# Reordering of the attention pipeline's instruction streams on the tensor, scalar and vector engines, with finer score signalling and a rebalanced key copy

A Trainium2 kernel in raw Bass, reviewed for correctness before it was run.

## The reference

~~~python
import numpy as np
import jax
import jax.numpy as jnp
def _softmax(x, axis=-1):
    return jax.nn.softmax(x, axis=axis)
def _gelu(x):
    return jax.nn.gelu(x, approximate=True)
def _silu(x):
    return jax.nn.silu(x)
def _sigmoid(x):
    return jax.nn.sigmoid(x)
def _layernorm(x, axis=-1, eps=1e-05):
    m = jnp.mean(x, axis=axis, keepdims=True)
    v = jnp.var(x, axis=axis, keepdims=True)
    return (x - m) / jnp.sqrt(v + eps)
def _scatter_add(tgt, idx, src, axis=0):
    return tgt.at[idx].add(src)
def _segment_sum(src, seg, n):
    return jax.ops.segment_sum(src, seg, n)
kernel_name = 'mk_early_fusion_d1_tok_img1024_r4_230333'
def setup_inputs(seed: int=0):
    np.random.seed(seed)
    _w = jnp.asarray
    def _rec_inputs():
        import jax
        import jax.numpy as jnp
        _rk = jax.random.key(seed)
        x = -0.00016672 + 0.999947 * jax.random.normal(jax.random.fold_in(_rk, 1), (64, 3, 96, 96), jnp.float32)
        txt = 0.00180885 + 1.15405 * jax.random.normal(jax.random.fold_in(_rk, 2), (64, 32, 256), jnp.float32)
        return (x, txt)
    x, txt = _rec_inputs()
    def _L0_tok_setup():
        import jax, jax.numpy as jnp
        import numpy as np
        B, C, H, W = (64, 3, 96, 96)
        P = 16
        HP, WP = (H // P, W // P)
        N = HP * WP
        F = C * P * P
        D = 256
        key = jax.random.key(seed)
        k1, k2, k3, k4, k5 = jax.random.split(key, 5)
        data = jax.random.normal(k1, (B, C, H, W), dtype=jnp.float32)
        lim = 1.0 / np.sqrt(F)
        W_lin = jax.random.uniform(k2, (D, F), minval=-lim, maxval=lim, dtype=jnp.float32)
        b_lin = jax.random.uniform(k3, (D,), minval=-lim, maxval=lim, dtype=jnp.float32)
        class_token = jax.random.normal(k4, (1, 1, D), dtype=jnp.float32)
        position_embeddings = jax.random.normal(k5, (1, N + 1, D), dtype=jnp.float32)
        return {'data': data, 'W_lin': W_lin, 'b_lin': b_lin, 'class_token': class_token, 'position_embeddings': position_embeddings}
    _L0_tok_all = _L0_tok_setup()
    _L0_tok_in = {k: v for k, v in _L0_tok_all.items() if k in ('W_lin', 'b_lin', 'class_token', 'position_embeddings')}
    del _L0_tok_all
    def _L0_attn_setup():
        import jax, jax.numpy as jnp
        import numpy as np
        import math
        D_MODEL = 256
        N_HEADS = 16
        Q_PROJ = D_MODEL // 4
        KV_PROJ = D_MODEL // 4
        DH = D_MODEL // N_HEADS
        LN_EPS = 1e-05
        def _layernorm(x, gamma, beta):
            mu = jnp.mean(x, axis=-1, keepdims=True)
            var = jnp.mean(jnp.square(x - mu), axis=-1, keepdims=True)
            return (x - mu) * jax.lax.rsqrt(var + LN_EPS) * gamma + beta
        key = jax.random.key(seed)
        ks = jax.random.split(key, 7)
        B, S = (2, 512)
        x = jax.random.normal(ks[0], (B, S, D_MODEL), dtype=jnp.float32)
        W_dq = 0.01 * jax.random.normal(ks[1], (D_MODEL, Q_PROJ), dtype=jnp.float32)
        W_uq = 0.01 * jax.random.normal(ks[2], (Q_PROJ, D_MODEL), dtype=jnp.float32)
        W_dkv = 0.01 * jax.random.normal(ks[3], (D_MODEL, KV_PROJ), dtype=jnp.float32)
        W_ukv = 0.01 * jax.random.normal(ks[4], (KV_PROJ, 2 * D_MODEL), dtype=jnp.float32)
        W_o = 0.01 * jax.random.normal(ks[5], (D_MODEL, D_MODEL), dtype=jnp.float32)
        return {'x': x, 'W_dq': W_dq, 'W_uq': W_uq, 'q_ln_g': jnp.ones((Q_PROJ,), jnp.float32), 'q_ln_b': jnp.zeros((Q_PROJ,), jnp.float32), 'W_dkv': W_dkv, 'W_ukv': W_ukv, 'kv_ln_g': jnp.ones((KV_PROJ,), jnp.float32), 'kv_ln_b': jnp.zeros((KV_PROJ,), jnp.float32), 'W_o': W_o}
    _L0_attn_all = _L0_attn_setup()
    _L0_attn_in = {k: v for k, v in _L0_attn_all.items() if k in ('W_dq', 'W_uq', 'q_ln_g', 'q_ln_b', 'W_dkv', 'W_ukv', 'kv_ln_g', 'kv_ln_b', 'W_o')}
    del _L0_attn_all
    def _L0_ffn_setup():
        import jax, jax.numpy as jnp
        import numpy as np
        TOP_K = 2
        key = jax.random.key(seed)
        k1, k2, k3, k4 = jax.random.split(key, 4)
        B, T, D, H, E = (2, 512, 256, 512, 8)
        x = jax.random.normal(k1, (B, T, D), dtype=jnp.float32)
        w12 = jax.random.normal(k2, (E, 2 * H, D), dtype=jnp.float32) * D ** (-0.5)
        w3 = jax.random.normal(k3, (E, D, H), dtype=jnp.float32) * H ** (-0.5)
        gate_w = jax.random.normal(k4, (E, D), dtype=jnp.float32) * D ** (-0.5)
        return {'x': x, 'w12': w12, 'w3': w3, 'gate_w': gate_w}
    _L0_ffn_all = _L0_ffn_setup()
    _L0_ffn_in = {k: v for k, v in _L0_ffn_all.items() if k in ('w12', 'w3', 'gate_w')}
    del _L0_ffn_all
    return {'x': x, 'txt': txt, 'L0_tok_W_lin': _L0_tok_in['W_lin'], 'L0_tok_b_lin': _L0_tok_in['b_lin'], 'L0_tok_class_token': _L0_tok_in['class_token'], 'L0_tok_position_embeddings': _L0_tok_in['position_embeddings'], 'L0_attn_W_dq': _L0_attn_in['W_dq'], 'L0_attn_W_uq': _L0_attn_in['W_uq'], 'L0_attn_q_ln_g': _L0_attn_in['q_ln_g'], 'L0_attn_q_ln_b': _L0_attn_in['q_ln_b'], 'L0_attn_W_dkv': _L0_attn_in['W_dkv'], 'L0_attn_W_ukv': _L0_attn_in['W_ukv'], 'L0_attn_kv_ln_g': _L0_attn_in['kv_ln_g'], 'L0_attn_kv_ln_b': _L0_attn_in['kv_ln_b'], 'L0_attn_W_o': _L0_attn_in['W_o'], 'L0_ffn_w12': _L0_ffn_in['w12'], 'L0_ffn_w3': _L0_ffn_in['w3'], 'L0_ffn_gate_w': _L0_ffn_in['gate_w']}
def reference(x, txt, L0_tok_W_lin, L0_tok_b_lin, L0_tok_class_token, L0_tok_position_embeddings, L0_attn_W_dq, L0_attn_W_uq, L0_attn_q_ln_g, L0_attn_q_ln_b, L0_attn_W_dkv, L0_attn_W_ukv, L0_attn_kv_ln_g, L0_attn_kv_ln_b, L0_attn_W_o, L0_ffn_w12, L0_ffn_w3, L0_ffn_gate_w):
    import jax
    import jax.numpy as jnp
    def _L0_tok_ref(data, W_lin, b_lin, class_token, position_embeddings):
        import jax, jax.numpy as jnp
        import numpy as np
        B, C, H, W = (64, 3, 96, 96)
        P = 16
        HP, WP = (H // P, W // P)
        N = HP * WP
        F = C * P * P
        D = 256
        b = data.shape[0]
        x = data.reshape(b, C, HP, P, WP, P)
        x = x.transpose(0, 2, 4, 1, 3, 5).reshape(b, N, F)
        x = jnp.einsum('bnf,df->bnd', x, W_lin) + b_lin
        cls = jnp.broadcast_to(class_token, (b, 1, D))
        out = jnp.concatenate([cls, x], axis=1) + position_embeddings
        return out
    def _L0_attn_ref(x, W_dq, W_uq, q_ln_g, q_ln_b, W_dkv, W_ukv, kv_ln_g, kv_ln_b, W_o):
        import jax, jax.numpy as jnp
        import numpy as np
        import math
        D_MODEL = 256
        N_HEADS = 16
        Q_PROJ = D_MODEL // 4
        KV_PROJ = D_MODEL // 4
        DH = D_MODEL // N_HEADS
        LN_EPS = 1e-05
        def _layernorm(x, gamma, beta):
            mu = jnp.mean(x, axis=-1, keepdims=True)
            var = jnp.mean(jnp.square(x - mu), axis=-1, keepdims=True)
            return (x - mu) * jax.lax.rsqrt(var + LN_EPS) * gamma + beta
        B, S, D = x.shape
        cq = _layernorm(x @ W_dq, q_ln_g, q_ln_b)
        Q = cq @ W_uq
        ckv = _layernorm(x @ W_dkv, kv_ln_g, kv_ln_b)
        KV = ckv @ W_ukv
        K, V = (KV[..., :D], KV[..., D:])
        q = Q.reshape(B, S, N_HEADS, DH)
        k = K.reshape(B, S, N_HEADS, DH)
        v = V.reshape(B, S, N_HEADS, DH)
        scores = jnp.einsum('bqhd,bkhd->bhqk', q, k) / math.sqrt(float(DH))
        mask = jnp.tril(jnp.ones((S, S), dtype=scores.dtype))
        scores = scores * mask
        scores = jnp.where(scores == 0, -jnp.inf, scores)
        attn = jax.nn.softmax(scores, axis=-1)
        out = jnp.einsum('bhqk,bkhd->bqhd', attn, v).reshape(B, S, D)
        return out @ W_o.T
    def _L0_ffn_ref(x, w12, w3, gate_w):
        import jax, jax.numpy as jnp
        import numpy as np
        TOP_K = 2
        E = gate_w.shape[0]
        H = w3.shape[-1]
        scores = jnp.einsum('btd,ed->bte', x, gate_w)
        topk_scores, topk_idx = jax.lax.top_k(scores, TOP_K)
        topk_probs = jax.nn.softmax(topk_scores, axis=-1)
        total_probs = jnp.sum(jax.nn.one_hot(topk_idx, E, dtype=topk_probs.dtype) * topk_probs[..., None], axis=-2)
        h12 = jnp.einsum('btd,ehd->bteh', x, w12)
        h1, h2 = (h12[..., :H], h12[..., H:])
        hidden = jax.nn.silu(h1) * h2
        expert_out = jnp.einsum('bteh,edh->bted', hidden, w3)
        y = jnp.sum(total_probs[..., None] * expert_out, axis=-2)
        return y
    h = _L0_tok_ref(x, L0_tok_W_lin, L0_tok_b_lin, L0_tok_class_token, L0_tok_position_embeddings)
    h = jnp.concatenate([h, txt], axis=1)
    h = h + _L0_attn_ref(_layernorm(h, axis=-1), L0_attn_W_dq, L0_attn_W_uq, L0_attn_q_ln_g, L0_attn_q_ln_b, L0_attn_W_dkv, L0_attn_W_ukv, L0_attn_kv_ln_g, L0_attn_kv_ln_b, L0_attn_W_o)
    h = h + _L0_ffn_ref(_layernorm(h, axis=-1), L0_ffn_w12, L0_ffn_w3, L0_ffn_gate_w)
    return h
_drawn_inputs = setup_inputs
def setup_inputs(seed=0):
    import zlib
    import numpy as np
    out = dict(_drawn_inputs(seed))
    spreads = {'L0_attn_q_ln_g': (1.0, 0.6),
     'L0_attn_q_ln_b': (0.0, 0.8),
     'L0_attn_kv_ln_g': (1.0, 0.6),
     'L0_attn_kv_ln_b': (0.0, 0.8)}
    factors = {'L0_attn_W_dq': 8.0,
     'L0_attn_W_uq': 8.0,
     'L0_attn_W_dkv': 5.381,
     'L0_attn_W_ukv': 4.059,
     'L0_attn_W_o': 4.355}
    for name, (base, spread) in spreads.items():
        noise = np.random.default_rng([zlib.crc32(name.encode()), seed]).standard_normal(out[name].shape)
        drawn = base * np.exp(spread * noise) if base else spread * noise
        out[name] = jnp.asarray(drawn.astype(out[name].dtype))
    for name, factor in factors.items():
        out[name] = (out[name] * factor).astype(out[name].dtype)
    return out
~~~

## The kernel before

This version passed the check below.

Parts that the change does not touch are left out, as marked.

~~~python
import concourse.bass as bass
from concourse import mybir
from contextlib import ExitStack
P = 128
BATCH, IMG, TXT = 64, 36, 32
S = 1 + IMG + TXT
TOKENS = BATCH * S
TOKEN_TILES = -(-TOKENS // P)
PADDED = TOKEN_TILES * P
D = 256
F = 768
FK = F // P
DK = D // P
IMG_TOKENS = BATCH * IMG
PER_TILE = P // IMG
EMB = PER_TILE * IMG
IMG_TILES = -(-BATCH // PER_TILE)
HEADS, DH = 16, 16
GROUPS = 4
UNITS = HEADS // GROUPS
PAIR = 2 * S
PROJ = D // 4
E = 8
TOP = 2
HID = 512
HK = HID // P
TILES = (TOKENS * TOP - E) // P + E
SLOTS = TILES * P
REC = D + 4
REC_ID, REC_SLOT, REC_P1, REC_P2 = D, D + 1, D + 2, D + 3
OUT_ROWS = TOKENS + P
EPS = 1e-5
MASKED = -1e30
def build(nc, patches, txt, w_lin, b_lin, cls, pos, w_down, gamma, beta, w_uq, w_ukv, w_o, w12, w3, gate, out):
    fp32 = mybir.dt.float32
    i32 = mybir.dt.int32
    ALU = mybir.AluOpType
    ACT = mybir.ActivationFunctionType
    AX = mybir.AxisListType
    h_rows = nc.dram_tensor("h_rows", [PADDED, D], fp32, kind="Internal").ap()
    slot_rows = nc.dram_tensor("slot_rows", [SLOTS, REC], fp32, kind="Internal").ap()
    ctx = ExitStack()
    with ctx:
        sems = {}
        def sem(name):
            sems[name] = ctx.enter_context(nc.semaphore(name))
            return sems[name]
        def sb(stack, name, shape, dt=fp32):
            return stack.enter_context(nc.sbuf_tensor(name, shape, dt))
        def ps(stack, name, shape, dt=fp32):
            return stack.enter_context(nc.psum_tensor(name, shape, dt))
# ... lines 52 to 58 left out
def until_gate(nc, sb, ps, sem, env):
    with ExitStack() as ctx:
        w_down_sb = sb(ctx, "w_down_sb", [P, DK, P])
        gamma_sb = sb(ctx, "gamma_sb", [P, 1])
        beta_sb = sb(ctx, "beta_sb", [P, 1])
        w_qk = [sb(ctx, f"w_qk{n}", [P, UNITS, P]) for n in range(2)]
        w_v = sb(ctx, "w_v", [P, D])
        w_o_sb = sb(ctx, "w_o_sb", [P, DK, D])
# ... lines 67 to 69 left out
        o_t = sb(ctx, "o_t", [P, DK, PADDED])
        k_diag = sb(ctx, "k_diag", [P, UNITS, GROUPS, PAIR])
        v_sb = [sb(ctx, f"v_sb{n}", [S, HEADS, DH + 1]) for n in range(2)]
        env = {**env, **locals()}
# ... lines 74 to 77 left out
def after(eng, semaphore, value):
    if not (isinstance(value, int) and value <= 0):
        eng.wait_ge(semaphore, value)
def run_steps(eng, body, head, end, total):
# ... lines 82 to 85 left out
    with eng.Fori(0, (end - head) // 2) as i:
        for j in range(2):
            body(i * 2 + (head + j), (head + j) % 2, lambda k: True)
    return peeled
def parity_count(unit, s, par):
# ... lines 91 to 95 left out
def embed(nc, sb, ps, sem, env):
    ALU = env["ALU"]
    patches, txt, h_rows, slot_rows, ident = (env[n] for n in ("patches", "txt", "h_rows", "slot_rows", "ident"))
    w_down_sb, gamma_sb, beta_sb, w_qk, w_v, w_o_sb, gate_sb, minus_half, o_t, k_diag, v_sb = (
        env[n] for n in ("w_down_sb", "gamma_sb", "beta_sb", "w_qk", "w_v", "w_o_sb", "gate_sb", "minus_half",
                         "o_t", "k_diag", "v_sb"))
    out, consts_ready, pads_cleared = env["out"], env["consts_ready"], env["pads_cleared"]
    by_batch = h_rows[0:TOKENS, :].rearrange("(b s) d -> b s d", s=S)
    with ExitStack() as ctx:
# ... lines 105 to 118 left out
        SMALL = 8
# ... lines 120 to 123 left out
        def _(sp):
            sp.dma_start(w_lin_sb[:, :, :], env["w_lin"].rearrange("(k p) d -> p k d", p=P)).then_inc(w_lin_in, 16)
            for t in range(IMG_TILES):
# ... lines 127 to 132 left out
                if t == 1:
# ... lines 134 to 137 left out
                    sp.wait_ge(zeros_made, 3)
                    spread = [w[:, :, :].rearrange("p u (g d) -> p (u g) d", g=GROUPS) for w in w_qk]
                    sp.dma_start(spread[0][0:PROJ, :, 0:DH],
                                 env["w_uq"].rearrange("p (h d) -> p h d", d=DH)).then_inc(small_in, 16)
# ... lines 142 to 150 left out
        def _(pool):
            for w in w_qk:
                pool.memset(w[:, :, :], 0.0).then_inc(zeros_made, 1)
            pool.memset(w_v[0:PROJ, :], 0.0).then_inc(zeros_made, 1)
            pool.memset(zero_rows[:, :], 0.0).then_inc(zeros_made, 1)
            pool.memset(minus_half[:, :], -0.5).then_inc(consts_ready, 1)
            for n in range(2):
                pool.memset(v_sb[n][:, :, :], 1.0).then_inc(consts_ready, 1)
            pool.memset(k_diag[:, :, :, :], 0.0).then_inc(consts_ready, 1)
            pool.memset(o_t[:, :, TOKENS:PADDED], 0.0).then_inc(consts_ready, 1)
            pool.memset(ident[:, :], 0.0).then_inc(consts_ready, 1)
# ... lines 162 to 203 left out
        def _(pe):
            pe.wait_ge(w_lin_in, 16)
            for t in range(IMG_TILES):
# ... lines 207 to 210 left out
                for k in range(FK):
                    mm = pe.matmul(ps_emb[t % 2][0:n, :], patch_sb[t % 2][:, k, 0:n], w_lin_sb[:, k, :],
                                   start=(k == 0), stop=(k == FK - 1))
                mm.then_inc(emb_mm, 1)
def compress(nc, sb, ps, sem, env):
    ALU, ACT = env["ALU"], env["ACT"]
    h_rows, rows, ident, minus_half, w_down_sb, gamma_sb, beta_sb, c_t = (
        env[n] for n in ("h_rows", "rows", "ident", "minus_half", "w_down_sb", "gamma_sb", "beta_sb", "c_t"))
    with ExitStack() as ctx:
# ... lines 220 to 240 left out
        N = TOKEN_TILES
        HEAD, ALL = 5, N + 3
        END = HEAD + (N - HEAD) // 2 * 2
# ... lines 244 to 273 left out
        def _(act):
            def body(s, par, active):
# ... lines 276 to 281 left out
                if active(1):
                    act.wait_ge(xt_done, s)
                    after(act, down_done, s - 2)
                    act.activation(xn_t[1 - par][:, :, :], ps_xt[1 - par], ACT.Copy).then_inc(xt_copied, 1)
            run(act, body)
        @block.tensor
        def _(pe):
            def body(s, par, active):
                if active(2):
                    pe.wait_ge(xt_copied, s - 1)
                    after(pe, cn_ready, s - 3)
                    for k in range(DK):
                        mm = pe.matmul(ps_down[par], xn_t[par][:, k, :], w_down_sb[:, k, :], start=(k == 0),
                                       stop=(k == DK - 1))
                    mm.then_inc(down_done, 1)
                if active(3):
                    pe.wait_ge(cn_ready, s - 2)
                    after(pe, ct_copied, s - 4)
                    pe.transpose(ps_ct[1 - par], cn[1 - par][:, :], ident[:, :]).then_inc(ct_done, 1)
                if active(1):
                    pe.wait_ge(xn_ready, s)
                    after(pe, xt_copied, s - 2)
                    for k in range(DK):
                        mm = pe.transpose(ps_xt[1 - par][:, k, :], xn[1 - par][:, k * P:(k + 1) * P], ident[:, :])
                    mm.then_inc(xt_done, 1)
            run(pe, body)
        @block.vector
        def _(dve):
            def body(s, par, active):
                if active(1):
                    dve.wait_ge(rstd1_done, s)
                    after(dve, xt_done, s - 2)
                    dve.tensor_scalar(xn[1 - par][:, :], h_in[1 - par][:, :], mv1[:, 0:1], rstd1[:, 0:1], ALU.subtract,
                                      ALU.mult).then_inc(xn_ready, 1)
                if active(3):
                    dve.wait_ge(rstd_c_done, s - 2)
                    after(dve, ct_done, s - 4)
                    for n in range(2):
                        last = dve.tensor_scalar(cn[1 - par][:, n * PROJ:(n + 1) * PROJ],
                                                 ps_down[1 - par][:, n * PROJ:(n + 1) * PROJ], mv_c[:, n, 0:1],
                                                 rstd_c[:, n:n + 1], ALU.subtract, ALU.mult)
                    last.then_inc(cn_ready, 1)
                if active(0):
# ... lines 325 to 332 left out
                    dve.bn_stats(stats_c[:, 1, :], ps_down[par][:, PROJ:P]).then_inc(stats_c_done, 1)
                if active(0):
                    dve.bn_aggr(mv1[:, :], stats1[:, :]).then_inc(aggr1, 1)
                    dve.wait_ge(aggr1, s + 1)
                if active(2):
                    dve.wait_ge(stats_c_done, s - 1)
                if active(0):
                    dve.tensor_scalar(mv1[:, 1:2], mv1[:, 1:2], EPS, None, ALU.add).then_inc(mv1_done, 1)
                if active(2):
                    for n in range(2):
                        stat = dve.bn_aggr(mv_c[:, n, :], stats_c[:, n, :])
                    stat.then_inc(aggr_c, 1)
                    dve.wait_ge(aggr_c, s - 1)
                    dve.tensor_scalar(mv_c[:, :, 1], mv_c[:, :, 1], EPS, None, ALU.add).then_inc(mv_c_done, 1)
            run(dve, body)
def attention(nc, sb, ps, sem, env):
    ALU, ACT, AX = env["ALU"], env["ACT"], env["AX"]
    w_qk, w_v, c_t, o_t, k_diag, v_sb, ident = (
        env[n] for n in ("w_qk", "w_v", "c_t", "o_t", "k_diag", "v_sb", "ident"))
    with ExitStack() as ctx:
        c_pair = sb(ctx, "c_pair", [P, PAIR])
        q_t = sb(ctx, "q_t", [P, UNITS, PAIR])
        scores = [sb(ctx, f"scores{n}", [S, HEADS, S]) for n in range(2)]
        probs = [sb(ctx, f"probs{n}", [S, HEADS, S]) for n in range(2)]
        zeros_out = sb(ctx, "zeros_out", [S, HEADS, S])
        row_max = sb(ctx, "row_max", [S, HEADS])
        p_t = [sb(ctx, f"p_t{n}", [S, GROUPS * S]) for n in range(2)]
        inv_sum = sb(ctx, "inv_sum", [S, HEADS])
        o_norm = sb(ctx, "o_norm", [S, HEADS, DH])
        ps_scores = ps(ctx, "ps_scores", [P, UNITS, 512])
        ps_pt = [ps(ctx, f"ps_pt{n}", [P, 512]) for n in range(2)]
        ps_out = ps(ctx, "ps_out", [P, 512])
        ps_v = ps(ctx, "ps_v", [P, 512])[0:S, 0:D]
        ps_o = ps_out[0:S, 0:HEADS * (DH + 1)].rearrange("p (h d) -> p h d", h=HEADS)
        ps_ot = ps_out[:, HEADS * (DH + 1):HEADS * (DH + 1) + DK * S].rearrange("p (k s) -> p k s", k=DK)
        pair_ready = sem("pair_ready")
        k_copied = sem("k_copied")
        qk_done, q_copied = sem("qk_done"), sem("q_copied")
        v_done, v_copied = sem("v_done"), sem("v_copied")
        scores_done, scores_copied, causal_done = sem("scores_done"), sem("scores_copied"), sem("causal_done")
        zero_marked, zero_masked, max_done, shifted, exp_done = (
            sem("zero_marked"), sem("zero_masked"), sem("max_done"), sem("shifted"), sem("exp_done"))
        pt_done, pt_copied, pv_unit = sem("pt_done"), sem("pt_copied"), sem("pv_unit")
        inv_done, o_ready, ot_done, ot_copied = sem("inv_done"), sem("o_ready"), sem("ot_done"), sem("ot_copied")
        HEAD, END, ALL = 6, BATCH, BATCH + 4
        block = ctx.enter_context(nc.Block())
        def run(eng, body):
            peeled = run_steps(eng, body, HEAD, END, BATCH)
            for s in range(END, ALL):
                peeled(s, BATCH)
        @block.gpsimd
        def _(pool):
            masked = pool.to_reg(MASKED)
            def body(s, par, active):
                if active(0) and par == 0:
                    after(pool, v_done, s)
                    src = c_t[:, s * S:s * S + PAIR] if isinstance(s, int) else c_t[:, bass.ds(s * S, PAIR)]
                    pool.tensor_copy(c_pair[:, :], src).then_inc(pair_ready, 2)
                if active(1):
                    copied = s if isinstance(s, int) else pool.to_reg(s)
                    pool.wait_ge(env["consts_ready"], 7)
                    pool.wait_ge(scores_copied, copied)
                    sc = scores[1 - par]
                    pool.affine_select(out=sc[:, :, :], in_=sc[:, :, :], compare_op=ALU.is_ge, fill=masked, base=0,
                                       pattern=[[0, HEADS], [-1, S]], channel_multiplier=1).then_inc(causal_done, 1)
            run(pool, body)
        def key_block(eng_copy, g):
            part = slice(32 * g, 32 * g + 32)
            return eng_copy(k_diag[part, :, g, :].rearrange("p (a u) s -> p a u s", a=2),
                            ps_scores[part, 2:4, 0:2 * PAIR].rearrange("p a (u s) -> p a u s", u=2))
        ON_ACT = 1
        @block.scalar
        def _(act):
            def body(s, par, active):
                def copy_turned(u):
                    n = (s - 3) * UNITS + u
                    act.wait_ge(pt_done, n + 1)
                    after(act, pv_unit, n - 1)
                    act.activation(p_t[u % 2][:, :], ps_pt[u % 2][0:S, 0:GROUPS * S], ACT.Copy).then_inc(pt_copied, 1)
                if active(1):
                    act.wait_ge(scores_done, s)
                    after(act, shifted, s - 2)
                    act.activation(scores[1 - par][:, :, :].rearrange("p (u g) s -> p u (g s)", u=UNITS),
                                   ps_scores[0:S, :, 0:GROUPS * S], ACT.Copy).then_inc(scores_copied, 1)
                if active(4):
                    b = s - 4
                    act.wait_ge(ot_done, s - 3)
                    dst = o_t[:, :, b * S:(b + 1) * S] if isinstance(b, int) else o_t[:, :, bass.ds(b * S, S)]
                    act.activation(dst, ps_ot, ACT.Copy).then_inc(ot_copied, 1)
                if active(3):
                    copy_turned(0)
                    copy_turned(1)
                if active(0) and par == 0:
                    act.wait_ge(qk_done, s + 1)
                    act.activation(q_t[:, :, :].rearrange("p (a u) s -> p a (u s)", a=2), ps_scores[:, 0:2, 0:2 * PAIR],
                                   ACT.Copy).then_inc(q_copied, 2)
                    act.wait_ge(qk_done, s + 2)
                    for g in range(ON_ACT):
                        key_block(lambda o, i: act.activation(o, i, ACT.Copy), g).then_inc(k_copied, 1)
                if active(3):
                    copy_turned(2)
                    copy_turned(3)
                if active(1):
                    act.wait_ge(v_done, s)
                    after(act, pv_unit, (s - 2) * UNITS)
                    act.activation(v_sb[1 - par][:, :, 0:DH], ps_v.rearrange("p (h d) -> p h d", h=HEADS),
                                   ACT.Copy).then_inc(v_copied, 1)
                if active(2):
                    act.wait_ge(shifted, s - 1)
                    act.activation(probs[par][:, :, :], probs[par][:, :, :], ACT.Exp,
                                   scale=float(DH) ** -0.5).then_inc(exp_done, 1)
            run(act, body)
        @block.tensor
        def _(pe):
            def body(s, par, active):
                if active(1):
                    pe.wait_ge(q_copied, s + par)
                    pe.wait_ge(k_copied, (s + par) * 2)
                    after(pe, scores_copied, s - 1)
                    at = (1 - par) * S
                    for u in range(UNITS):
                        mm = pe.matmul(ps_scores[0:S, u, 0:GROUPS * S], q_t[:, u, at:at + S],
                                       k_diag[:, u, :, at:at + S], start=True, stop=True)
                    mm.then_inc(scores_done, 1)
                    after(pe, v_copied, s - 1)
                    pe.matmul(ps_v, c_pair[:, at:at + S], w_v[:, :], start=True, stop=True).then_inc(v_done, 1)
                if active(4):
                    pe.wait_ge(o_ready, s - 3)
                    for k in range(DK):
                        mm = pe.transpose(ps_ot[:, k, :],
                                          o_norm[:, k * (P // DH):(k + 1) * (P // DH), :].rearrange("p h d -> p (h d)"),
                                          ident[0:S, 0:S])
                    mm.then_inc(ot_done, 1)
                def turn(u):
                    n = (s - 3) * UNITS + u
                    if u == 0:
                        pe.wait_ge(exp_done, s - 2)
                    after(pe, pt_copied, n - 1)
                    for g in range(GROUPS):
                        mm = pe.transpose(ps_pt[u % 2][0:S, g * S:(g + 1) * S], probs[1 - par][:, u * GROUPS + g, :],
                                          ident[0:S, 0:S])
                    mm.then_inc(pt_done, 1)
                def times_v(u):
                    n = (s - 3) * UNITS + u
                    if u == 0:
                        pe.wait_ge(v_copied, s - 2)
                        after(pe, o_ready, s - 3)
                        after(pe, ot_copied, s - 3)
                    pe.wait_ge(pt_copied, n + 1)
                    for g in range(GROUPS):
                        mm = pe.matmul(ps_o[:, u * GROUPS + g, :], p_t[u % 2][:, g * S:(g + 1) * S],
                                       v_sb[1 - par][:, u * GROUPS + g, :], start=True, stop=True)
                    mm.then_inc(pv_unit, 1)
                if active(3):
                    turn(0)
                    turn(1)
                if active(0) and par == 0:
                    pe.wait_ge(pair_ready, s + 2)
                    after(pe, scores_copied, s)
                    for n in range(2):
                        for u in range(UNITS):
                            mm = pe.matmul(ps_scores[:, 2 * n + u // 2, (u % 2) * PAIR:(u % 2 + 1) * PAIR],
                                           w_qk[n][:, u, :], c_pair[:, :], start=True, stop=True)
                        mm.then_inc(qk_done, 1)
                if active(3):
                    times_v(0)
                    turn(2)
                    times_v(1)
                    turn(3)
                    times_v(2)
                    times_v(3)
            run(pe, body)
        @block.vector
        def _(dve):
            def body(s, par, active):
                if active(4):
                    dve.wait_ge(pv_unit, (s - 3) * UNITS)
                    dve.reciprocal(inv_sum[:, :], ps_o[:, :, DH]).then_inc(inv_done, 1)
                if active(2):
                    dve.wait_ge(causal_done, s - 1)
                    dve.tensor_scalar(zeros_out[:, :, :], scores[par][:, :, :], 0.0, MASKED, ALU.is_equal,
                                      ALU.mult).then_inc(zero_marked, 1)
                if active(4):
                    dve.wait_ge(inv_done, s - 3)
                    after(dve, ot_done, s - 4)
                    dve.tensor_tensor(o_norm[:, :, :], ps_o[:, :, 0:DH],
                                      inv_sum[:, :].unsqueeze(2).to_broadcast([S, HEADS, DH]),
                                      ALU.mult).then_inc(o_ready, 1)
                if active(2):
                    dve.wait_ge(zero_marked, s - 1)
                    dve.tensor_tensor(scores[par][:, :, :], scores[par][:, :, :], zeros_out[:, :, :],
                                      ALU.add).then_inc(zero_masked, 1)
                    dve.wait_ge(zero_masked, s - 1)
                    dve.tensor_reduce(row_max[:, :], scores[par][:, :, :], AX.X, ALU.max).then_inc(max_done, 1)
                    dve.wait_ge(max_done, s - 1)
                    after(dve, pt_done, (s - 3) * UNITS)
                    dve.tensor_tensor(probs[par][:, :, :], scores[par][:, :, :],
                                      row_max[:, :].unsqueeze(2).to_broadcast([S, HEADS, S]),
                                      ALU.subtract).then_inc(shifted, 1)
                if active(0) and par == 0:
                    dve.wait_ge(qk_done, s + 2)
                    for g in range(ON_ACT, GROUPS):
                        key_block(dve.tensor_copy, g).then_inc(k_copied, 1)
            run(dve, body)
def output(nc, sb, ps, sem, env):
    ALU, ACT = env["ALU"], env["ACT"]
    out, rows, scores_all, ident, minus_half, w_o_sb, gate_sb, o_t = (
        env[n] for n in ("out", "rows", "scores_all", "ident", "minus_half", "w_o_sb", "gate_sb", "o_t"))
    with ExitStack() as ctx:
        o_tile = [sb(ctx, f"o_tile{n}", [P, DK, P]) for n in range(2)]
        h_out = [sb(ctx, f"h_out{n}", [P, D]) for n in range(2)]
        stats2 = sb(ctx, "stats2", [P, 6])
        mv2 = sb(ctx, "mv2", [P, 2])
        rstd2 = sb(ctx, "rstd2", [P, 1])
        xn2 = [sb(ctx, f"xn2{n}", [P, D]) for n in range(2)]
        xn2_t = [sb(ctx, f"xn2_t{n}", [P, DK, P]) for n in range(2)]
        ps_wo = [ps(ctx, f"ps_wo{n}", [P, 512])[:, 0:D] for n in range(2)]
        ps_x2t = [ps(ctx, f"ps_x2t{n}", [P, 512])[:, 0:D].rearrange("p (k s) -> p k s", k=DK) for n in range(2)]
        ps_gate = [ps(ctx, f"ps_gate{n}", [P, 512])[:, 0:E] for n in range(2)]
        o_ready, wo_done, h_out_ready = sem("o_tile_ready"), sem("wo_done"), sem("h_out_ready")
        h_stored = [sem(f"h_stored{n}") for n in range(2)]
        stats2_done, aggr2, mv2_done, rstd2_done = (
            sem("stats2_done"), sem("aggr2"), sem("mv2_done"), sem("rstd2_done"))
        xn2_ready, row_kept = sem("xn2_ready"), sem("row_kept")
        x2t_done, x2t_copied, gate_done, gate_copied = (
            sem("x2t_done"), sem("x2t_copied"), sem("gate_done"), sem("gate_copied"))
        N = TOKEN_TILES
        HEAD, ALL = 5, N + 3
        END = HEAD + (N - HEAD) // 2 * 2
        block = ctx.enter_context(nc.Block())
        def run(eng, body):
            peeled = run_steps(eng, body, HEAD, END, N)
            for s in range(END, ALL):
                peeled(s, N)
        @block.sync
        def _(sp):
            def body(s, par, active):
                if active(1):
                    sp.wait_ge(h_out_ready, s)
                    b = s - 1
                    dst = out[b * P:(b + 1) * P, :] if isinstance(b, int) else out[bass.ds(b * P, P), :]
                    sp.dma_start(dst, h_out[1 - par][:, :]).then_inc(h_stored[1 - par], 16)
            run(sp, body)
            for n in range(2):
                sp.wait_ge(h_stored[n], 16 * len(range(n, N, 2)))
        @block.gpsimd
        def _(pool):
            def body(s, par, active):
                if active(1):
                    pool.wait_ge(mv2_done, s)
                    after(pool, xn2_ready, s - 1)
                    pool.tensor_tensor(rstd2[:, :], mv2[:, 1:2], minus_half[:, 0:1], ALU.pow).then_inc(rstd2_done, 1)
                if active(2):
                    pool.wait_ge(xn2_ready, s - 1)
                    pool.tensor_copy(row_of(rows, s - 2), xn2[par][:, :]).then_inc(row_kept, 1)
            run(pool, body)
        @block.scalar
        def _(act):
            def body(s, par, active):
                if active(0):
                    after(act, wo_done, s - 1)
                    src = o_t[:, :, s * P:(s + 1) * P] if isinstance(s, int) else o_t[:, :, bass.ds(s * P, P)]
                    act.activation(o_tile[par][:, :, :], src, ACT.Copy).then_inc(o_ready, 1)
                if active(3):
                    act.wait_ge(x2t_done, s - 2)
                    after(act, gate_done, s - 4)
                    act.activation(xn2_t[1 - par][:, :, :], ps_x2t[1 - par], ACT.Copy).then_inc(x2t_copied, 1)
            run(act, body)
        @block.tensor
        def _(pe):
            def body(s, par, active):
                if active(0):
                    pe.wait_ge(o_ready, s + 1)
                    after(pe, h_out_ready, s - 1)
                    for k in range(DK):
                        mm = pe.matmul(ps_wo[par], o_tile[par][:, k, :], w_o_sb[:, k, :], start=(k == 0),
                                       stop=(k == DK - 1))
                    mm.then_inc(wo_done, 1)
                if active(2):
                    pe.wait_ge(xn2_ready, s - 1)
                    after(pe, x2t_copied, s - 3)
                    for k in range(DK):
                        mm = pe.transpose(ps_x2t[par][:, k, :], xn2[par][:, k * P:(k + 1) * P], ident[:, :])
                    mm.then_inc(x2t_done, 1)
                if active(3):
                    pe.wait_ge(x2t_copied, s - 2)
                    after(pe, gate_copied, s - 4)
                    for k in range(DK):
                        mm = pe.matmul(ps_gate[1 - par], xn2_t[1 - par][:, k, :], gate_sb[:, k, :], start=(k == 0),
                                       stop=(k == DK - 1))
                    mm.then_inc(gate_done, 1)
            run(pe, body)
        @block.vector
        def _(dve):
            def body(s, par, active):
# ... lines 628 to 633 left out
                if active(2):
# ... lines 635 to 637 left out
                    dve.tensor_scalar(xn2[par][:, :], h_out[par][:, :], mv2[:, 0:1], rstd2[:, 0:1], ALU.subtract,
                                      ALU.mult).then_inc(xn2_ready, 1)
                if active(1):
                    dve.wait_ge(h_out_ready, s)
# ... lines 642 to 654 left out
def route_and_experts(nc, outer, sb, ps, sem, env):
# ... lines 656 to 658 left out
    NT = TOKEN_TILES
    ctx = ExitStack()
    with ctx:
# ... lines 662 to 720 left out
        HEAD, END, ALL = 4, TILES, TILES + 2
# ... lines 722 to 770 left out
        def _(dve):
# ... lines 772 to 784 left out
            ranks = tie_rank[:, :].unsqueeze(1).to_broadcast([P, NT, E])
            scores = scores_all
            for n in range(TOP):
                link(dve.tensor_reduce(top[n][:, :], scores[:, :, :], AX.X, ALU.max))
                link(dve.tensor_tensor(work[:, :, :], scores[:, :, :], per_expert(top[n][:, :]), ALU.is_equal))
                link(dve.tensor_tensor(work[:, :, :], work[:, :, :], ranks, ALU.mult))
                link(dve.tensor_reduce(small[:, :], work[:, :, :], AX.X, ALU.max))
                link(dve.tensor_tensor(first[n][:, :, :], work[:, :, :], per_expert(small[:, :]), ALU.is_equal))
                if n == 0:
                    link(dve.scalar_tensor_tensor(rest[:, :, :], first[0][:, :, :], MASKED, scores_all[:, :, :],
                                                  ALU.mult, ALU.add))
                    scores = rest
            link(dve.tensor_tensor(both[:, :, :], first[0][:, :, :], first[1][:, :, :], ALU.add))
            dve.memset(both[TOKENS - (NT - 1) * P:P, NT - 1, :], 0.0).then_inc(both_ready, 1)
# ... lines 799 to 802 left out
            link(dve.tensor_copy(rows[:, :, REC_P1], top[1][:, :]))
            link(dve.tensor_tensor(rows[:, :, REC_P2], top[1][:, :], small[:, :], ALU.mult))
            link(dve.tensor_copy(rows[:, :, REC_ID], token_i[:, :]))
            dve.wait_ge(prefix_done, 1)
            link(dve.tensor_copy(work[:, :, :], ps_total.rearrange("p (b e) -> p b e", e=E)))
            for e in range(E):
                last = dve.tensor_tensor_scan(running[:, :, e], ones[:, 0:NT], work[:, :, e], 0.0, ALU.mult, ALU.add)
            link(last)
            link(dve.tensor_scalar(count_i[:, :], running[:, NT - 1, :], float(P - 1), None, ALU.add))
            link(dve.tensor_scalar(count_i[:, :], count_i[:, :], P.bit_length() - 1, None, ALU.arith_shift_right))
            link(dve.tensor_copy(tiles_f[:, :], count_i[:, :]))
            link(dve.tensor_tensor_scan(tile_end[:, :], ones[:, 0:E], tiles_f[:, :], 0.0, ALU.mult, ALU.add))
            link(dve.tensor_tensor(tile_start[:, :], tile_end[:, :], tiles_f[:, :], ALU.subtract))
            link(dve.tensor_scalar(tiles_f[:, :], tile_start[:, :], float(P), None, ALU.mult))
            link(dve.tensor_tensor(work2[:, :, :], running[:, :, :], work[:, :, :], ALU.subtract))
            link(dve.tensor_tensor(work2[:, :, :], work2[:, :, :], ps_prefix.rearrange("p (b e) -> p b e", e=E), ALU.add))
            link(dve.tensor_tensor(work2[:, :, :], work2[:, :, :],
                                   tiles_f[:, :].unsqueeze(1).to_broadcast([P, NT, E]), ALU.add))
            for n in range(TOP):
                link(dve.tensor_tensor(work[:, :, :], work2[:, :, :], first[n][:, :, :], ALU.mult))
                link(dve.tensor_reduce(slot_f[:, n, :], work[:, :, :], AX.X, ALU.add))
            link(dve.tensor_copy(rows[:, :, REC_SLOT], slot_f[:, 0, :]))
# ... lines 825 to 830 left out
            def body(s, par, active):
                if active(1):
# ... lines 833 to 838 left out
                    dve.tensor_scalar(is_first[:, :], x[:, REC_SLOT:REC_SLOT + 1], mine[:, 0:1], None,
                                      ALU.is_equal).then_inc(first_known, 1)
                    dve.wait_ge(first_known, t + 1)
                    dve.tensor_scalar(second_p[:, :], is_first[:, :], 0.0, x[:, REC_P2:REC_P2 + 1], ALU.is_equal,
                                      ALU.mult).then_inc(second_known, 1)
                    dve.tensor_scalar(pad_row[:, :], x[:, REC_ID:REC_ID + 1], 0.0, trash_row[:, 0:1], ALU.is_equal,
                                      ALU.mult).then_inc(pad_known, 1)
                    dve.tensor_scalar(mine[:, :], mine[:, :], float(2 * P), None, ALU.add).then_inc(slot_moved, 1)
                    dve.wait_ge(second_known, t + 1)
                    dve.scalar_tensor_tensor(weight[1 - par][:, :], is_first[:, :], x[:, REC_P1:REC_P1 + 1],
                                             second_p[:, :], ALU.mult, ALU.add).then_inc(weight_known, 1)
                    dve.wait_ge(pad_known, t + 1)
                    after(dve, y_added, 16 * (t - 1) if isinstance(t, int) else (t - 1) * 16)
                    dve.scalar_tensor_tensor(dest[1 - par][:, :], pad_row[:, :], -1.0, x[:, REC_ID:REC_ID + 1],
                                             ALU.add, ALU.add).then_inc(dest_known, 1)
                if active(2):
# ... lines 855 to 858 left out
                    dve.tensor_scalar(y_sb[par][:, :], ps_y[:, 0:D], weight[par][:, 0:1], None,
                                      ALU.mult).then_inc(y_ready, 1)
                if active(1):
                    t = s - 1
                    dve.wait_ge(silu_done, t + 1)
                    after(dve, ht_done, t - 1)
                    dve.tensor_tensor(hidden[1 - par][:, :], gated[:, :], ps_h[1 - par][:, 1, :],
                                      ALU.mult).then_inc(hidden_ready, 1)
            peeled = run_steps(dve, body, HEAD, END, TILES)
            for s in range(END, ALL):
                peeled(s, TILES)
        @block.scalar
        def _(act):
# ... lines 872 to 878 left out
            def body(s, par, active):
                if active(0):
                    act.wait_ge(xt_done, s + 1)
                    after(act, h_done, s - 1)
                    act.activation(x_t[par][:, :, :], ps_xt[:, :, :], ACT.Copy).then_inc(xt_copied, 1)
                if active(2):
                    act.wait_ge(ht_done, s - 1)
                    act.activation(hidden_t[0][:, :, :], ps_ht[:, :, :], ACT.Copy).then_inc(ht_copied, 1)
                if active(1):
                    act.wait_ge(h_done, s)
# ... lines 889 to 894 left out
        def _(pe):
            pe.wait_ge(both_ready, 1)
            pe.wait_ge(made, 6)
            choice = both[:, :, :].rearrange("p b e -> p (b e)")
            pe.matmul(ps_prefix, before[:, :], choice, start=True, stop=True)
            pe.matmul(ps_total, ones[:, :], choice, start=True, stop=True).then_inc(prefix_done, 1)
            pe.wait_ge(slots_ready, 1)
            pe.wait_ge(tile_expert_ready, 1)
            pe.wait_ge(weights_in, 16 * 2 * E)
            def body(s, par, active):
                if active(0):
                    pe.wait_ge(x_loaded[par], 16 * (s // 2 + 1) if isinstance(s, int) else (s - par + 2) * 8)
                    after(pe, xt_copied, s)
                    for k in range(DK):
                        mm = pe.transpose(ps_xt[:, k, :], x_in[par][:, k * P:(k + 1) * P], ident[:, :])
                    mm.then_inc(xt_done, 1)
                if active(2):
                    pe.wait_ge(hidden_ready, s - 1)
                    for c in range(HK):
                        mm = pe.transpose(ps_ht[:, c, :], hidden[par][:, c * P:(c + 1) * P], ident[:, :])
                    mm.then_inc(ht_done, 1)
                if active(1):
                    t = s - 1
# ... lines 918 to 920 left out
                    for half in range(2):
                        for k in range(DK):
                            mm = pe.matmul(ps_h[1 - par][:, half, :], x_t[1 - par][:, k, :],
                                           W12[:, bass.ds(e * (DK * 2 * HID) + (k * 2 + half) * HID, HID)],
                                           start=(k == 0), stop=(k == DK - 1))
                    mm.then_inc(h_done, 1)
                if active(2):
                    t = s - 2
# ... lines 929 to 931 left out
                    for c in range(HK):
                        mm = pe.matmul(ps_y[:, 0:D], hidden_t[0][:, c, :],
                                       W3[:, bass.ds(e * (HK * D) + c * D, D)],
                                       start=(c == 0), stop=(c == HK - 1))
                    mm.then_inc(y_done, 1)
            def expert_of(t):
                at = tile_expert_i[0:1, t:t + 1] if isinstance(t, int) else tile_expert_i[0:1, bass.ds(t, 1)]
                return pe.value_load(at, min_val=0, max_val=E - 1)
            peeled = run_steps(pe, body, HEAD, END, TILES)
            for s in range(END, ALL):
                peeled(s, TILES)
def kernel(**inputs):
# ... lines 944 to 970 left out
    args = {k: nc.dram_tensor(k, v.shape, mb.dt.from_np(v.dtype), kind="ExternalInput").ap() for k, v in arrays.items()}
    out = nc.dram_tensor("out", [OUT_ROWS, D], mb.dt.float32, kind="ExternalOutput").ap()
# ... lines 973 to 976 left out
~~~

## The change

The change interleaves the score matmuls with the probability transposes and splits the Q/K projection into two parts placed between the value matmuls, so that the tensor engine has work while it would otherwise wait for copies. The key half is projected first, so the block-diagonal key copies can start while the query half is still being computed. Key copies are now split two and two between the scalar and vector engines, and each score matmul signals on its own. The scalar and vector streams are reordered to serve the tensor engine in the order in which it now asks.

~~~diff
--- before.py
+++ after.py
@@ -399,40 +399,42 @@
         def key_block(eng_copy, g):
             part = slice(32 * g, 32 * g + 32)
             return eng_copy(k_diag[part, :, g, :].rearrange("p (a u) s -> p a u s", a=2),
                             ps_scores[part, 2:4, 0:2 * PAIR].rearrange("p a (u s) -> p a u s", u=2))
-        ON_ACT = 1
+        ON_ACT = 2
         @block.scalar
         def _(act):
             def body(s, par, active):
                 def copy_turned(u):
                     n = (s - 3) * UNITS + u
                     act.wait_ge(pt_done, n + 1)
                     after(act, pv_unit, n - 1)
                     act.activation(p_t[u % 2][:, :], ps_pt[u % 2][0:S, 0:GROUPS * S], ACT.Copy).then_inc(pt_copied, 1)
-                if active(1):
-                    act.wait_ge(scores_done, s)
-                    after(act, shifted, s - 2)
-                    act.activation(scores[1 - par][:, :, :].rearrange("p (u g) s -> p u (g s)", u=UNITS),
-                                   ps_scores[0:S, :, 0:GROUPS * S], ACT.Copy).then_inc(scores_copied, 1)
+                if active(3):
+                    copy_turned(0)
+                    copy_turned(1)
                 if active(4):
                     b = s - 4
                     act.wait_ge(ot_done, s - 3)
                     dst = o_t[:, :, b * S:(b + 1) * S] if isinstance(b, int) else o_t[:, :, bass.ds(b * S, S)]
                     act.activation(dst, ps_ot, ACT.Copy).then_inc(ot_copied, 1)
-                if active(3):
-                    copy_turned(0)
-                    copy_turned(1)
+                if active(1):
+                    act.wait_ge(scores_done, s * UNITS)
+                    after(act, shifted, s - 2)
+                    act.activation(scores[1 - par][:, :, :].rearrange("p (u g) s -> p u (g s)", u=UNITS),
+                                   ps_scores[0:S, :, 0:GROUPS * S], ACT.Copy).then_inc(scores_copied, 1)
+                if active(3):
+                    copy_turned(2)
                 if active(0) and par == 0:
                     act.wait_ge(qk_done, s + 1)
+                    for g in range(ON_ACT):
+                        key_block(lambda o, i: act.activation(o, i, ACT.Copy), g).then_inc(k_copied, 1)
+                if active(3):
+                    copy_turned(3)
+                if active(0) and par == 0:
+                    act.wait_ge(qk_done, s + 2)
                     act.activation(q_t[:, :, :].rearrange("p (a u) s -> p a (u s)", a=2), ps_scores[:, 0:2, 0:2 * PAIR],
                                    ACT.Copy).then_inc(q_copied, 2)
-                    act.wait_ge(qk_done, s + 2)
-                    for g in range(ON_ACT):
-                        key_block(lambda o, i: act.activation(o, i, ACT.Copy), g).then_inc(k_copied, 1)
-                if active(3):
-                    copy_turned(2)
-                    copy_turned(3)
                 if active(1):
                     act.wait_ge(v_done, s)
                     after(act, pv_unit, (s - 2) * UNITS)
                     act.activation(v_sb[1 - par][:, :, 0:DH], ps_v.rearrange("p (h d) -> p h d", h=HEADS),
@@ -444,20 +446,20 @@
             run(act, body)
         @block.tensor
         def _(pe):
             def body(s, par, active):
-                if active(1):
-                    pe.wait_ge(q_copied, s + par)
-                    pe.wait_ge(k_copied, (s + par) * 2)
-                    after(pe, scores_copied, s - 1)
-                    at = (1 - par) * S
-                    for u in range(UNITS):
-                        mm = pe.matmul(ps_scores[0:S, u, 0:GROUPS * S], q_t[:, u, at:at + S],
-                                       k_diag[:, u, :, at:at + S], start=True, stop=True)
-                    mm.then_inc(scores_done, 1)
+                at = (1 - par) * S
+                def score(u):
+                    if u == 0:
+                        pe.wait_ge(q_copied, s + par)
+                        pe.wait_ge(k_copied, (s + par) * 2)
+                        after(pe, scores_copied, s - 1)
+                    pe.matmul(ps_scores[0:S, u, 0:GROUPS * S], q_t[:, u, at:at + S], k_diag[:, u, :, at:at + S],
+                              start=True, stop=True).then_inc(scores_done, 1)
+                def values():
                     after(pe, v_copied, s - 1)
                     pe.matmul(ps_v, c_pair[:, at:at + S], w_v[:, :], start=True, stop=True).then_inc(v_done, 1)
-                if active(4):
+                def turn_output():
                     pe.wait_ge(o_ready, s - 3)
                     for k in range(DK):
                         mm = pe.transpose(ps_ot[:, k, :],
                                           o_norm[:, k * (P // DH):(k + 1) * (P // DH), :].rearrange("p h d -> p (h d)"),
@@ -482,24 +484,41 @@
                     for g in range(GROUPS):
                         mm = pe.matmul(ps_o[:, u * GROUPS + g, :], p_t[u % 2][:, g * S:(g + 1) * S],
                                        v_sb[1 - par][:, u * GROUPS + g, :], start=True, stop=True)
                     mm.then_inc(pv_unit, 1)
+                def project(n):
+                    if n == 1:
+                        pe.wait_ge(pair_ready, s + 2)
+                        after(pe, scores_copied, s)
+                    for u in range(UNITS):
+                        mm = pe.matmul(ps_scores[:, 2 * n + u // 2, (u % 2) * PAIR:(u % 2 + 1) * PAIR],
+                                       w_qk[n][:, u, :], c_pair[:, :], start=True, stop=True)
+                    mm.then_inc(qk_done, 1)
+                if active(1):
+                    score(0)
                 if active(3):
                     turn(0)
+                if active(1):
+                    score(1)
+                if active(3):
                     turn(1)
-                if active(0) and par == 0:
-                    pe.wait_ge(pair_ready, s + 2)
-                    after(pe, scores_copied, s)
-                    for n in range(2):
-                        for u in range(UNITS):
-                            mm = pe.matmul(ps_scores[:, 2 * n + u // 2, (u % 2) * PAIR:(u % 2 + 1) * PAIR],
-                                           w_qk[n][:, u, :], c_pair[:, :], start=True, stop=True)
-                        mm.then_inc(qk_done, 1)
+                if active(4):
+                    turn_output()
+                if active(1):
+                    score(2)
+                    values()
+                    score(3)
                 if active(3):
                     times_v(0)
                     turn(2)
+                if active(0) and par == 0:
+                    project(1)
+                if active(3):
                     times_v(1)
                     turn(3)
+                if active(0) and par == 0:
+                    project(0)
+                if active(3):
                     times_v(2)
                     times_v(3)
             run(pe, body)
         @block.vector
@@ -507,19 +526,17 @@
             def body(s, par, active):
                 if active(4):
                     dve.wait_ge(pv_unit, (s - 3) * UNITS)
                     dve.reciprocal(inv_sum[:, :], ps_o[:, :, DH]).then_inc(inv_done, 1)
-                if active(2):
-                    dve.wait_ge(causal_done, s - 1)
-                    dve.tensor_scalar(zeros_out[:, :, :], scores[par][:, :, :], 0.0, MASKED, ALU.is_equal,
-                                      ALU.mult).then_inc(zero_marked, 1)
-                if active(4):
                     dve.wait_ge(inv_done, s - 3)
                     after(dve, ot_done, s - 4)
                     dve.tensor_tensor(o_norm[:, :, :], ps_o[:, :, 0:DH],
                                       inv_sum[:, :].unsqueeze(2).to_broadcast([S, HEADS, DH]),
                                       ALU.mult).then_inc(o_ready, 1)
                 if active(2):
+                    dve.wait_ge(causal_done, s - 1)
+                    dve.tensor_scalar(zeros_out[:, :, :], scores[par][:, :, :], 0.0, MASKED, ALU.is_equal,
+                                      ALU.mult).then_inc(zero_marked, 1)
                     dve.wait_ge(zero_marked, s - 1)
                     dve.tensor_tensor(scores[par][:, :, :], scores[par][:, :, :], zeros_out[:, :, :],
                                       ALU.add).then_inc(zero_masked, 1)
                     dve.wait_ge(zero_masked, s - 1)
@@ -529,9 +546,9 @@
                     dve.tensor_tensor(probs[par][:, :, :], scores[par][:, :, :],
                                       row_max[:, :].unsqueeze(2).to_broadcast([S, HEADS, S]),
                                       ALU.subtract).then_inc(shifted, 1)
                 if active(0) and par == 0:
-                    dve.wait_ge(qk_done, s + 2)
+                    dve.wait_ge(qk_done, s + 1)
                     for g in range(ON_ACT, GROUPS):
                         key_block(dve.tensor_copy, g).then_inc(k_copied, 1)
             run(dve, body)
 def output(nc, sb, ps, sem, env):
~~~

## The check

The check is the build for the chip, then a run in the instruction-level simulator with its race detector on. The run must end, and the outputs must be finite and agree with the reference within bounds. The ways it can end:

A. it passes
B. a data race: two accesses to the same memory (SBUF, PSUM or DRAM) that nothing orders, a PSUM bank conflict among them
C. a semaphore race: a wait that different increments can meet, or an increment or clear that is not ordered with a wait and can change what the wait sees
D. deadlock or hang: instructions wait on each other for ever, whether the build finds the cycle, the simulator stops, or the run times out
E. NaN or inf turns up in an output or on the way
F. wrong values: finite, but they differ from the reference by more than the check allows
G. a read of memory that was never written or still holds another tile's data, or an access out of bounds
H. the build refuses the kernel: no space, an operand or instruction that the hardware rules do not allow, or a check of the builder such as low-precision accumulation
I. the chip stops the program with an error

## The review, before the run

Notation: step `s` runs 0..67, stage k handles item `s-k`, and `par = s % 2`. Steps 6..63 run in the loop and the rest are peeled.

**`ps_scores`, the place that deserves the least trust.** Its four banks hold Q/K projections and scores in turn.
- `project(1)` now runs first and writes banks 2 and 3. `project(0)` follows, writes banks 0 and 1, and has no wait of its own.
- It needs none. `project(1)` earlier in the same stream has waited for `pair_ready >= s+2` and `scores_copied >= s`. The second means the scalar engine has read all four banks for item `s-1`.
- `qk_done` is `s` before a pair, `s+1` after `project(1)` and `s+2` after `project(0)`. The key copies read `ps_scores[part, 2:4, ...]` and wait for `s+1` on both engines. The `q_t` copy reads `0:2` and waits for `s+2`. The swapped waits match the swapped order.
- While `project(0)` writes banks 0 and 1, the key copies read banks 2 and 3. ACT covers partitions 0–63 and DVE 64–127, so the two readers share banks but no quadrant. The Trainium skill's PSUM page puts the collision rule at bank × quadrant.
- The next writer is `score(0)` at `s+1`. It waits for `q_copied >= s+2` and `k_copied >= 2s+4`, so every copy has finished.

**`k_copied`.** `ON_ACT = 2` gives 2 ACT and 2 DVE increments, still 4 per pair. The wait `(s + par) * 2` is 4 at s=1 and 2, 8 at s=3, and 128 at s=64. Neither engine can add increments for a later pair before `qk_done` moves, so each wait needs all four.

**`scores_done`.** It now rises 4 per step, and its only reader waits for `s * UNITS`: 4 at s=1, 256 at s=64. The copy therefore still sees all four banks.

**`q_t` and `k_diag` overwrites.** The copies at even `s` follow `qk_done >= s+1`. Those projection matmuls come after `score(3)` of the same step in PE order.

**`c_pair`.** The pool engine overwrites it after `v_done >= s`. `values()` at `s` precedes `project(1)`, so PE does not wait for the pool before releasing it.

**`ps_out`.** `turn_output()` waits for `o_ready >= s-3`, so both DVE reads of `ps_o` are over. `times_v(0)` waits for `o_ready` and `ot_copied`. The next reciprocal waits for `pv_unit`, which comes after both.

**`ps_pt` and `p_t`.** With n=(s-3)·4+u, `turn(2)` needs the copy of unit 0 and `turn(3)` that of unit 1. `copy_turned(2)` needs `times_v(0)` and `copy_turned(3)` needs `times_v(1)`. Each producer comes earlier in its stream.

**Deadlock, traced through one even step.**
- PE: score 0, turn 0, score 1, turn 1, turn_output, score 2, values, score 3, times_v 0, turn 2, project 1, times_v 1, turn 3, project 0, times_v 2 and 3.
- ACT: turned 0 and 1, output, scores, turned 2, keys, turned 3, `q_t`, values, exp.
- `turn_output` needs DVE's `o_norm`, which is now first on DVE and needs only the previous step's `pv_unit`.
- `project(1)` needs the score copy, which needs turned 0 and 1 and the output copy; all their PE sources are earlier.
- `times_v(3)` needs turned 3, which sits behind the key copies, and those need only `project(1)`.
- The value copy waits for `pv_unit >= (s-2)*4`, met by `times_v(3)` of the same step, which does not need that copy.
- No cycle appears.

**Head and tail.** s=0 runs only the projections. s=1 waits for 2 and 4, which step 0 supplies. s=3 and s=4 skip the non-positive waits. s=64..67 have no stage 0, and the totals (q 64, k 128) meet the waits.

**DVE.** `inv_done` is still waited for before `inv_sum` is read. The order of `zeros_out`, `scores` and `row_max` is kept.

**`v_sb`, `probs`, `scores`.** Parities and release waits are unchanged.

**Accumulation and numerics.** Every attention matmul is a single `start=True, stop=True` group, so interleaving breaks no partial sum. Moving one fp32 copy from DVE to ACT does not alter values.

**Build.** `s * UNITS` has the same form as the existing `(s - 2) * UNITS`, and no new memory is allocated.

Chances: A 93%, B 2.5%, C 1%, D 1.5%, E 0.3%, F 0.7%, G 0.3%, H 0.5%, I 0.2%.

Forecast: A

## The result

The version passed the check.

## Which parts matter

Each of these was run through the same check:

- the change without its part at lines 412 to 429 (from `if active(1):`) of the kernel before: failed with a data race ("PsumBankConflict: PSUM bank conflict (core 0): Activation READ(ps_scores) and the earlier PE WRITE(ps_scores) both use PSUM bank 0, partitions 0-31, and nothing orders them: the earlier instruction is PE instruction #312 and engine Activation is only synchronized with PE instructions through #311. Two engines may not access one 2048-byte PSUM bank within the same 32-partition quadrant at the same time, reads included and whether or not their bytes overlap (here partitions 0-127 on PE and 0-127 on Activation): the bank is one single-ported RAM per partiti")

## Why

**The projection waits.** The old tensor engine loop `for n in range(2)` wrote banks 0 and 1 of `ps_scores` first (the Q half, n = 0) and banks 2 and 3 second. The new code issues `project(1)` first and `project(0)` after `turn(3)`. Before an even step's projection `qk_done` stands at s, so s + 1 now means "keys projected" and s + 2 means "queries projected as well".

The scalar engine follows. The key copies sit under `act.wait_ge(qk_done, s + 1)` and read `ps_scores[part, 2:4, ...]`. The `q_t` copy sits under `act.wait_ge(qk_done, s + 2)` and reads `ps_scores[:, 0:2, 0:2 * PAIR]`. The vector engine's key copies also move to s + 1.

The run without the part at lines 412 to 429 decides this point. Its restored lines put `act.wait_ge(qk_done, s + 1)` before the `q_t` copy again, and the check fails with a PSUM bank conflict on `ps_scores`, bank 0. The reported footprints are partitions 0-127 on both engines.
- On the scalar engine that fits only the `q_t` copy. The score copy reads `0:S`, which is 69 partitions, and a key copy reads 32.
- On the tensor engine it fits only a projection matmul, because a score matmul writes `0:S`. In bank 0 that means `project(0)`.
- Being synchronised only through the instruction just before the write fits a wait met by the last matmul of `project(1)`, with `project(0)` directly behind it, as at s = 0 and s = 2, where stage 3 is not yet active.

**The release before the projection.** `project(0)` has no wait. It is covered because `project(1)`, earlier in the same engine's stream, waits for `pair_ready` at s + 2 and `scores_copied` at s. The guard moved with the order to `if n == 1:`. Left at n == 0, `project(1)` could read `c_pair` early and write banks 2 and 3 under the score copy (not run).

**The score count.** Every score matmul now increments `scores_done`, four per step, and the reader waits for `s * UNITS`. At s = 1 that is 4, so all four banks are written before the copy. With the old wait of 1, `score(0)` alone would release a copy that reads four banks (not run on its own). This line lies in the same left-out part, but the reported conflict is on the `q_t` copy, so that run does not test the count separately.

**The key copy split.** `ON_ACT = 2` gives two increments from each of the scalar and vector engines. The sum is still four per pair, which matches `pe.wait_ge(k_copied, (s + par) * 2)`: 4 at s = 1 and s = 2, 8 at s = 3. The two engines read the same banks on partitions 0–63 and 64–127, so no 32-partition quadrant is shared.

**Progress.** On the tensor engine `project(1)` comes after `score(3)` and `turn(2)`. Its wait on `scores_copied` needs the score copy, which sits behind `copy_turned(0)`, `copy_turned(1)` and the output copy. Those need `turn(0)`, `turn(1)` and `turn_output()`, all earlier than `project(1)`. `copy_turned(3)` sits behind the key copies, which need `project(1)`, and `times_v(3)` comes last. Each of these waits points backwards.

**What is not settled.** Only one part was left out in a run. The guard move, the `ON_ACT` change and the vector reordering rest on the code and on the pass as a whole. The full text of the failing variant beyond the named lines is not printed.

## On a chip

The pass shows ordering and values in the simulator; it shows no speed gain, and no chip run is shown. The split key copies let the scalar and vector engines read the same banks at once in different quadrants, which the Trainium skill's PSUM page reports as measured clean on trn2.

## The review in hindsight

The forecast of A was right. The deciding step was the accounting of `qk_done`: "`qk_done` is `s` before a pair, `s+1` after `project(1)` and `s+2` after `project(0)`", followed by "The swapped waits match the swapped order." The run with part of the scalar stream left out failed on `ps_scores`, the buffer the review named as deserving the least trust, and the reported footprint fits the `q_t` copy whose wait the review checked.

The review also closed the missing wait in `project(0)` by pointing at the wait earlier in the same stream, and it gave numbers for `scores_done` and `k_copied`. Those counts agree with the pass, although no run isolates them. No real flaw shows in its argument.

## What to carry to other kernels

When a producer's parts are issued in a new order but share one counting semaphore, the counts before the last can change their meaning; here the last still means that all parts are done. List every consumer with the banks it reads and the count it waits for, and check that this count is reached only after those banks are written. The run here that restored, among other lines of the scalar stream, the old wait before the `q_t` copy failed with a PSUM bank conflict. A reported partition range and bank can be matched against the slices in the code to find which of several copies is at fault.
